# A change to a kernel

A Trainium2 kernel in raw Bass. Each change is traced through the code before it is run; then its result is given, and at the end why.

## The inputs

From the reference program:

~~~python
kernel_name = 'mk_gnn_resnorm_d2_gnn_r32_2594b8'
~~~

The reference program's inputs, by name, type and shape:

~~~text
x: float32 [3125, 16]
src: int32 [103125]
dst: int32 [103125]
edge_attr_13: float32 [103125, 13]
L0_gnn_W1: float32 [16, 16]
L0_gnn_b1: float32 [16]
L0_gnn_W2: float32 [16, 16]
L0_gnn_b2: float32 [16]
L1_gnn_fnet_w1: float32 [13, 32]
L1_gnn_fnet_b1: float32 [32]
L1_gnn_fnet_w2: float32 [32, 256]
L1_gnn_fnet_b2: float32 [256]
L1_gnn_gru_w_ih: float32 [48, 16]
L1_gnn_gru_w_hh: float32 [48, 16]
L1_gnn_gru_b_ih: float32 [48]
L1_gnn_gru_b_hh: float32 [48]
~~~

## The kernel

This version passes the check below. Parts that the changes do not touch are left out, as marked.

~~~python
import concourse.bass as bass
from concourse import mybir
from contextlib import ExitStack
NODES, FEAT, EDGES, EDGE_FEAT, HIDDEN = 3125, 16, 103125, 13, 32
P = 125
NT = NODES // P
# ... lines 7 to 26 stand in the diff
    with ctx:
        def sb(name, shape, dt=f32):
            return ctx.enter_context(nc.sbuf_tensor(name, shape, dt))
# ... lines 30 to 38 stand in the diff
        first_f = sb("first_f", [CH + 1, CHUNKS])
        ident = sb("ident", [P, P])
# ... lines 41 to 75 stand in the diff
        inv_deg = sb("inv_deg", [P, NT, 1])
# ... lines 77 to 79 left out
        flag_f = sb("flag_f", [1, 1])
# ... lines 81 to 93 stand in the diff
        dst_ready = sem("dst_ready")
        bases_ready = sem("bases_ready")
        flags_sum = sem("flags_sum")
        flag_ready = sem("flag_ready")
        v_step = sem("v_step")
        onehot_ready = sem("onehot_ready")
# ... lines 100 to 109 stand in the diff
        placed = sem("placed")
        added = sem("added")
        mlp_done = sem("mlp_done")
        hidden_ready = sem("hidden_ready")
# ... lines 114 to 116 left out
        g_hidden_copied = sem("g_hidden_copied")
        g_transposed = sem("g_transposed")
        g_hidden_ready = sem("g_hidden_ready")
        g_weights = sem("g_weights")
        g_prod_ready = sem("g_prod_ready")
        g_msg_ready = sem("g_msg_ready")
# ... lines 123 to 125 left out
        table_ready = sem("table_ready")
# ... lines 127 to 131 left out
        node_free = sem("node_free")
# ... lines 133 to 136 left out
        sqrt_in = sem("sqrt_in")
# ... lines 138 to 167 stand in the diff
                      (bih[:, :], bih_in.to_broadcast([P, GATES])), (bhh[:, :], bhh_in.to_broadcast([P, GATES]))]
# ... lines 169 to 183 stand in the diff
            sp.wait_ge(out_stored, 16)
        @block.gpsimd
        def _(pool):
            pool.wait_ge(flag_ready, 1)
            general = pool.value_load(flag_i[0:1, 0:1], min_val=0, max_val=1)
# ... lines 189 to 204 stand in the diff
                        pool.wait_ge(g_idx_ready, t + (1 + (ph - 1) * TILES))
                        pool.sem_inc(gather_turn, 1)
                        pool.indirect_dma_start(
                            out=g_x[:, :], out_offset=None, in_=tables[ph],
                            in_offset=bass.IndirectOffsetOnAxis(ap=g_idx[:, 0:1], axis=0)
                        ).then_inc(g_gathered[ph], 16)
                pool.nop()
# ... lines 212 to 235 stand in the diff
                if ph == GRU1:
                    act.wait_ge(hidden_ready, CHUNKS)
                if ph > DEG:
                    act.wait_ge(table_turned, ph)
                    for b in range(7):
                        w = min(4, NT - 4 * b) * P
# ... lines 242 to 254 stand in the diff
                with act.Else():
                    if ph == GCN1:
                        steps(act, relu_hidden)
# ... lines 258 to 264 stand in the diff
                    nc.scalar.activation(gate_i[:, :, 0:32], gate_i[:, :, 0:32], ACT.Sigmoid).then_inc(rz_out, 1)
# ... lines 266 to 271 left out
        def _(dve):
            chained = [0]
            def link(ins):
                chained[0] += 1
                ins.then_inc(v_step, 1)
                dve.wait_ge(v_step, chained[0])
# ... lines 278 to 289 stand in the diff
            from_chunk = hidden[:, TILES:2 * TILES]
            for n0, n1, b in ((0, half, 0), (half, TILES, 1)):
# ... lines 292 to 294 left out
                last = nc.vector.tensor_tensor(from_chunk[:, n0:n1].rearrange("p (c j) -> p c j", j=CH),
# ... lines 296 to 311 left out
            link(nc.vector.tensor_scalar(flag_f[:, :], bank[3][0:1, 0:1], 0.5, None, ALU.is_ge))
# ... lines 313 to 339 stand in the diff
                link(nc.vector.tensor_reduce(stat[:, :, :], y[:, :, :], AX.X, ALU.add))
# ... lines 341 to 344 left out
                nc.vector.tensor_scalar(var[:, :, :], var[:, :, :], 1.0 / FEAT, 1e-5, ALU.mult, ALU.add).then_inc(sqrt_in, 1)
                dve.wait_ge(sqrt_out, turn)
                link(nc.vector.reciprocal(var[:, :, :], var[:, :, :]))
                return nc.vector.tensor_tensor(to, y[:, :, :], var[:, :, :].to_broadcast([P, NT, FEAT]), ALU.mult)
# ... lines 349 to 376 stand in the diff
                        dve.wait_ge(mlp_done, CHUNKS)
                    with dve.Fori(0, TILES) as t:
                        if ph > DEG:
                            dve.wait_ge(g_blocks, t + (1 + ph * TILES))
# ... lines 381 to 387 stand in the diff
                                                           dst_f[:, ds(t, 1)], ALU.add, ALU.is_equal)
                        last.then_inc(g_wide_ready, 1)
                        if ph > DEG:
# ... lines 391 to 401 stand in the diff
                            part = acc[:, b * BLK:(b + 1) * BLK]
                            last = nc.vector.tensor_tensor(part, part, bank[b][0:FEAT, 0:BLK], ALU.add)
                        last.then_inc(g_added, 1)
                    dve.wait_ge(g_added, 1 + (ph + 1) * TILES)
                dve.nop().then_inc(node_free, 1)
                dve.wait_ge(node_sums, ph + 1)
                if ph == DEG:
                    count = bank[7][0:P, 0:NT * FEAT].rearrange("p (t f) -> p t f", f=FEAT)[:, :, 0:1]
                    nc.vector.tensor_scalar(stat[:, :, :], count, 1.0, None, ALU.max)
                    nc.vector.tensor_scalar(var[:, :, :], count, 1.0, None, ALU.add).then_inc(sqrt_in, 1)
                    dve.wait_ge(sqrt_out, 1)
                    link(nc.vector.reciprocal(dinv[:, :, :], var[:, :, :]))
                    link(nc.vector.reciprocal(inv_deg[:, :, :], stat[:, :, :]))
# ... lines 415 to 420 stand in the diff
                    link(nc.vector.tensor_tensor(y[:, :, :], y[:, :, :], gb[ph - GCN1][:, :].rearrange("p (o f) -> p o f", o=1)
                                                 .to_broadcast([P, NT, FEAT]), ALU.add))
                    dve.wait_ge(table_stored, 16 * ph)
                    dve.wait_ge(table_turned, ph)
                    if ph == GCN1:
                        link(nc.vector.tensor_scalar(y[:, :, :], y[:, :, :], 0.0, None, ALU.max))
                        nc.vector.tensor_tensor(table[:, :, :], y[:, :, :], dinv[:, :, :].to_broadcast([P, NT, FEAT]),
                                                ALU.mult).then_inc(table_ready, 1)
                    else:
# ... lines 430 to 435 stand in the diff
                    def bias(ap, w):
                        return ap.rearrange("p (o g) -> p o g", o=1).to_broadcast([P, NT, w])
                    for b in range(3):
# ... lines 439 to 442 left out
                        last = nc.vector.tensor_tensor(gate_h[:, t0:t1, :], bank[3 + b][0:P, 0:w].rearrange("p (t g) -> p t g", g=GATES),
# ... lines 444 to 446 left out
                    nc.vector.tensor_tensor(gate_i[:, :, 0:32], gate_i[:, :, 0:32], gate_h[:, :, 0:32], ALU.add).then_inc(rz_in, 1)
                    dve.wait_ge(rz_out, ph - GRU1 + 1)
                    link(nc.vector.tensor_tensor(gate_n[:, :, 0:16], gate_i[:, :, 0:16], gate_h[:, :, 32:48], ALU.mult))
                    nc.vector.tensor_tensor(gate_n[:, :, 0:16], gate_n[:, :, 0:16], gate_i[:, :, 32:48], ALU.add).then_inc(n_in, 1)
# ... lines 451 to 454 left out
                    if ph == GRU1:
# ... lines 456 to 461 stand in the diff
                        nc.vector.tensor_copy(y[:, :, :], z[:, :, :]).then_inc(out_ready, 1)
        @block.tensor
        def _(pe):
            mm = nc.tensor.matmul
            pe.wait_ge(dst_ready, 1)
            pe.wait_ge(consts_in, 16 * (N_CONSTS + 1))
# ... lines 468 to 470 left out
            mm(bank[2][0:SLOTS, 0:CHUNKS], slot_matrix[:, :], first_f[:, :], start=True, stop=True).then_inc(bases_ready, 1)
            pe.wait_ge(flags_sum, 1)
            mm(bank[3][0:1, 0:1], stat[:, 0, :], ones[:, 0:1], start=True, stop=True).then_inc(flags_sum, 1)
# ... lines 474 to 495 stand in the diff
                for j in range(CH):
                    if ph >= GRU1:
                        win = xwin[s][:, j * 128:(j + 1) * 128].rearrange("p (n i) -> p n i", i=FEAT)
                        for q in range(4):
# ... lines 500 to 511 stand in the diff
                    part = sums_sb[s][:, :].rearrange("p (m r) -> p r m", r=4)
                    for r in range(4):
                        mm(to, part[:, r, :], w2q[:, r, :], start=(r == 0), stop=False)
                    mm(to, xsum_sb[s][:, :], b2m[:, :], start=False, stop=True).then_inc(slotted, 1)
                else:
                    mm(to, xsum_sb[s][:, :], ident[0:FEAT, 0:FEAT], start=True, stop=True).then_inc(slotted, 1)
# ... lines 518 to 534 stand in the diff
                    for t in range(NT):
                        last = mm(bank[t // 4][0:FEAT, (t % 4) * P:(t % 4 + 1) * P], table[:, t, :], ident[:, :],
                                  start=True, stop=True)
# ... lines 538 to 571 stand in the diff
                        what = ones[:, 0:FEAT] if ph == DEG else g_x[:, :] if ph <= GCN2 else g_msg[:, :]
                        pe.wait_ge(g_wide_ready, t + (1 + ph * TILES))
                        pe.wait_ge(g_added, t + (1 + ph * TILES))
                        for b in range(BLOCKS):
                            last = mm(bank[b][0:FEAT, 0:BLK], what, wide[:, b * BLK:(b + 1) * BLK], start=True, stop=True)
                        last.then_inc(g_blocks, 1)
                pe.nop()
                pe.wait_ge(node_free, ph + 1)
                if ph == DEG:
                    for t in range(NT):
                        last = mm(bank[7][0:P, t * FEAT:(t + 1) * FEAT], acc_view(t), ident[0:FEAT, 0:FEAT], start=True, stop=True)
                    last.then_inc(node_sums, 1)
                elif ph <= GCN2:
# ... lines 585 to 597 stand in the diff
    import concourse.bacc as bacc
    from concourse.bass_utils import run_bass_kernel_spmd
    def flat(name, shape):
        return np.ascontiguousarray(np.asarray(inputs[name]).reshape(shape))
    def turned(name, shape):
        return np.ascontiguousarray(np.asarray(inputs[name]).reshape(shape).T)
    slot_matrix = np.concatenate([np.kron(np.eye(CH), np.ones((1, WIN))), np.tile(np.arange(WIN), (1, CH))])
# ... lines 605 to 611 stand in the diff
        "gw1": flat("L0_gnn_W1", (FEAT, FEAT)), "gb1": flat("L0_gnn_b1", (1, FEAT)),
# ... lines 613 to 617 left out
        "iota": np.tile(np.arange(BLK, dtype=np.float32), (P, 1)),
# ... lines 619 to 627 left out
~~~

## The check

Each version is built for the chip and then run in the instruction-level simulator with its race detector on. The run must end, and the outputs must be finite and agree with the reference within bounds. A version can fail by a data race, a semaphore race, a deadlock, NaN or inf, wrong values, a read of memory that it has not written, or a refusal by the build. The simulator fills memory that was never written with NaN and refuses most reads of bytes that still belong to an earlier tile.

## Change 1, to the kernel above

~~~diff
--- before.py
+++ after.py
@@ -7,20 +7,25 @@
 TILES = EDGES // P
 CH = 11
 CHUNKS = TILES // CH
+POOL_T = 5
+PE_T = CH - POOL_T
+KEYS = 5
+EC = PE_T * P
 WIN = 8
 SLOTS = CH * WIN
 SPAN = 64
 BLK = 456
 BLOCKS = 7
 ACCW = BLK * BLOCKS
+BASE, TURN = 32, 64
 GATES = 3 * FEAT
 CW = CH * HIDDEN
 XW = CH * WIN * FEAT
-PAIRS = 34
+QUADS = 17
 DEG, GCN1, GCN2, GRU1, GRU2 = range(5)
-def gnn_kernel(nc, x_in, src_in, dst_in, first_in, edge_t, w1_in, b1_in, gw1_in, gb1_in, gw2_in, gb2_in,
+def gnn_kernel(nc, x_in, src_in, src_flat, keys_in, dst_in, first_in, edge_t, w1_in, b1_in, gw1_in, gb1_in, gw2_in, gb2_in,
                w2_in, b2_in, wih_t, whh_t, bih_in, bhh_in, ident_in, iota_in, slot_in, out):
-    f32, i32 = mybir.dt.float32, mybir.dt.int32
+    f32, i32, bf16, f16 = mybir.dt.float32, mybir.dt.int32, mybir.dt.bfloat16, mybir.dt.float16
     ALU, ACT, AX = mybir.AluOpType, mybir.ActivationFunctionType, mybir.AxisListType
     ds = bass.ds
     ctx = ExitStack()
@@ -30,9 +35,8 @@
         def sem(name):
             return ctx.enter_context(nc.semaphore(name))
         src_i = sb("src_i", [P, TILES], i32)
-        dst_i = sb("dst_i", [P, TILES], i32)
         dst_f = sb("dst_f", [P, TILES])
-        onehot = sb("onehot", [P, TILES, WIN])
+        onehot = sb("onehot", [P, TILES, WIN], bf16)
         hidden = sb("hidden", [P, TILES * HIDDEN])
         slot_node = sb("slot_node", [SLOTS, CHUNKS])
         first_i = sb("first_i", [CH, CHUNKS], i32)
@@ -41,35 +45,49 @@
         iota = sb("iota", [P, BLK])
         slot_matrix = sb("slot_matrix", [CH + 1, SLOTS])
         ones = sb("ones", [P, P])
+        ones_half = sb("ones_half", [P, FEAT], bf16)
         w1b1 = sb("w1b1", [EDGE_FEAT + 1, HIDDEN])
         w2q = sb("w2q", [128, 4, FEAT])
         b2m = sb("b2m", [FEAT, FEAT])
         w2row = sb("w2row", [HIDDEN, FEAT * FEAT])
-        b2row = sb("b2row", [1, FEAT * FEAT])
         gw = [sb("gw1", [FEAT, FEAT]), sb("gw2", [FEAT, FEAT])]
         gb = [sb("gb1", [P, FEAT]), sb("gb2", [P, FEAT])]
         wih = sb("wih", [FEAT, GATES])
-        whh = sb("whh", [FEAT, GATES])
+        whh = sb("whh", [TURN + FEAT, GATES])[TURN:TURN + FEAT, :]
+        gw_self = [sb(f"gw_self{k}", [TURN + FEAT, FEAT])[TURN:TURN + FEAT, :] for k in range(2)]
         bih = sb("bih", [P, GATES])
         bhh = sb("bhh", [P, GATES])
-        idx = [sb(f"idx{s}", [P, CH], i32) for s in range(2)]
-        xsrc = [sb(f"xsrc{s}", [P, CH, FEAT]) for s in range(2)]
+        keys = sb("keys", [P, KEYS])
+        low_hot = sb("low_hot", [P, TILES, KEYS], bf16)
+        idx = [sb(f"idx{s}", [P, POOL_T], i32) for s in range(4)]
+        xsrc = [sb(f"xsrc{s}", [P, CH, FEAT]) for s in range(4)]
+        key_row = [sb(f"key_row{s}", [P, EC], f16) for s in range(4)]
+        key_hot = [sb(f"key_hot{s}", [P, KEYS, EC], bf16) for s in range(2)]
+        window = [sb(f"window{s}", [P, SLOTS]) for s in range(2)]
         hidden_ring = [sb(f"hidden_ring{s}", [P, CW]) for s in range(2)]
         sums_sb = [sb(f"sums_sb{s}", [128, CW]) for s in range(2)]
         xsum_sb = [sb(f"xsum_sb{s}", [FEAT, SLOTS]) for s in range(2)]
         slots_sb = [sb(f"slots_sb{s}", [SLOTS, FEAT]) for s in range(2)]
         place = [sb(f"place{s}", [SLOTS, SPAN]) for s in range(2)]
+        dst_i = hidden[:, 6 * TILES:7 * TILES].bitcast(i32)
+        low_f, key_f, key_p = (hidden[:, k * TILES:(k + 1) * TILES] for k in (2, 3, 4))
+        key_f16 = hidden[:, 5 * TILES:6 * TILES].bitcast(f16)[:, 0:TILES]
         scratch = sb("scratch", [P, 3 * NT * GATES])
         edges_sb = [scratch[0:EDGE_FEAT + 1, s * CH * P:(s + 1) * CH * P] for s in range(2)]
         xwin = [scratch[:, s * XW:(s + 1) * XW] for s in range(2)]
         wide = scratch[:, 0:ACCW]
         gate_i, gate_h, gate_n = (scratch[:, k * NT * GATES:(k + 1) * NT * GATES]
                                   .rearrange("p (t g) -> p t g", g=GATES) for k in range(3))
-        acc = sb("acc", [FEAT, ACCW])
-        table_t = sb("table_t", [FEAT, NODES])
+        rows = sb("rows", [TURN + FEAT, ACCW])
+        acc = rows[0:FEAT, :]
+        table_t = rows[TURN:TURN + FEAT, 0:NODES]
+        first_dst = rows[BASE:BASE + 1, 0:TILES].bitcast(i32)
+        b2row = rows[BASE:BASE + 1, TILES:TILES + FEAT * FEAT]
         x0 = sb("x0", [P, NT, FEAT])
         x1 = sb("x1", [P, NT, FEAT])
         table = sb("table", [P, NT, FEAT])
+        parts = sb("parts", [P, 3, NT, FEAT], bf16)
+        picked = sb("picked", [P, PE_T, KEYS, FEAT])
         y = sb("y", [P, NT, FEAT])
         z = sb("z", [P, NT, FEAT])
         dinv = sb("dinv", [P, NT, 1])
@@ -81,13 +99,15 @@
         flag_i = sb("flag_i", [1, 1], i32)
         g_idx = sb("g_idx", [P, 1], i32)
         g_x = sb("g_x", [P, FEAT])
-        g_hidden = sb("g_hidden", [P, HIDDEN])
-        g_hidden_t = sb("g_hidden_t", [HIDDEN, P])
-        g_prod = sb("g_prod", [P, FEAT, FEAT])
+        g_hidden = hidden_ring[1][:, 0:HIDDEN]
+        g_hidden_t = hidden_ring[0][0:HIDDEN, 0:P]
+        g_prod = picked[:, :, :, :].rearrange("p j b f -> p (j b) f")[:, 0:FEAT, :]
         g_msg = sb("g_msg", [P, FEAT])
         bank = [ctx.enter_context(nc.psum_tensor(f"bank{i}", [128, 512], f32)) for i in range(8)]
-        sum_bank, slot_bank, place_bank, mlp_bank = bank[0:2], bank[2:4], bank[4:6], bank[6:8]
+        sum_bank, slot_bank, place_bank, pick_bank, mlp_bank = bank[0:2], bank[2:4], bank[4:6], bank[6], bank[7]
         tables = [None] + [nc.dram_tensor(f"table_dram{k}", [NODES, FEAT], f32).ap() for k in range(1, 5)]
+        keys_dram = nc.dram_tensor("keys_dram", [P, TILES], f16).ap()
+        keys_flat = keys_dram.rearrange("(o p) t -> o (p t)", o=1)
         ints_in = sem("ints_in")
         consts_in = sem("consts_in")
         edges_in = [sem(f"edges_in{s}") for s in range(2)]
@@ -100,10 +120,20 @@
         acc_zero = sem("acc_zero")
         idx_ready = sem("idx_ready")
         gather_turn = sem("gather_turn")
-        gathered = [None] + [[sem(f"gathered{k}_{s}") for s in range(2)] for k in range(1, 5)]
+        load_turn = sem("load_turn")
+        gathered = [None] + [[sem(f"gathered{k}_{s}") for s in range(4)] for k in range(1, 5)]
+        keys_made = sem("keys_made")
+        keys_stored = sem("keys_stored")
+        key_row_in = [sem(f"key_row_in{s}") for s in range(4)]
+        key_hot_ready = sem("key_hot_ready")
+        parts_ready = sem("parts_ready")
+        pick_done = sem("pick_done")
+        picked_low = sem("picked_low")
+        xsrc_ready = sem("xsrc_ready")
         xwin_ready = sem("xwin_ready")
         place_ready = sem("place_ready")
         summed = sem("summed")
+        window_copied = sem("window_copied")
         xsum_copied = sem("xsum_copied")
         slotted = sem("slotted")
         slots_copied = sem("slots_copied")
@@ -138,30 +168,38 @@
         sqrt_out = sem("sqrt_out")
         out_ready = sem("out_ready")
         out_stored = sem("out_stored")
-        N_CONSTS = 20
+        N_CONSTS = 23
+        SLOT_USES = [len(range(r, CHUNKS, 4)) for r in range(4)]
         ROOTS = (DEG, GCN2, GRU2)
         def steps(eng, step):
-            for c in range(5):
-                step(c, c % 2)
-            with eng.Fori(0, PAIRS) as i:
-                step(i * 2 + 5, 1)
-                step(i * 2 + 6, 0)
-            for c in (73, 74):
-                step(c, c % 2)
+            for c in range(4):
+                step(c, c % 2, c % 4, c // 4 + 1)
+            with eng.Fori(0, QUADS) as i:
+                for k in range(4, 8):
+                    step(i * 4 + k, k % 2, k % 4, i + (k // 4 + 1))
+            for c in (72, 73, 74):
+                step(c, c % 2, c % 4, c // 4 + 1)
+        def later(c, n):
+            return not isinstance(c, int) or c >= n
+        def within(c, ahead):
+            return not isinstance(c, int) or c + ahead < CHUNKS
         def acc_view(t):
             return acc[:, 0:NODES].rearrange("f (p t) -> f t p", t=NT)[:, t, :]
         block = ctx.enter_context(nc.Block())
         @block.sync
         def _(sp):
-            sp.dma_start(dst_i[:, :], dst_in).then_inc(ints_in, 16)
+            sp.dma_start(dst_i, dst_in).then_inc(ints_in, 16)
             sp.dma_start(first_i[:, :], first_in).then_inc(ints_in, 16)
+            sp.dma_start(first_dst, dst_in[0:1, :]).then_inc(ints_in, 16)
             sp.dma_start(src_i[:, :], src_in).then_inc(ints_in, 16)
-            loads = [(ident[:, :], ident_in), (iota[:, :], iota_in), (slot_matrix[:, :], slot_in),
+            sp.dma_start(low_f.bitcast(i32), src_flat).then_inc(ints_in, 16)
+            loads = [(ident[:, :], ident_in), (iota[:, :], iota_in), (keys[:, :], keys_in), (slot_matrix[:, :], slot_in),
                      (x0[:, :, :], x_in.rearrange("(p t) f -> p t f", t=NT)),
                      (w1b1[0:EDGE_FEAT, :], w1_in), (w1b1[EDGE_FEAT:EDGE_FEAT + 1, :], b1_in),
-                     (b2m[:, :], b2_in.rearrange("a (i o) -> (a i) o", o=FEAT)), (b2row[:, :], b2_in),
+                     (b2m[:, :], b2_in.rearrange("a (i o) -> (a i) o", o=FEAT)), (b2row, b2_in),
                      (w2row[:, :], w2_in), (gw[0][:, :], gw1_in), (gw[1][:, :], gw2_in),
-                     (wih[:, :], wih_t), (whh[:, :], whh_t)]
+                     (wih[:, :], wih_t), (whh, whh_t),
+                     (gw_self[0], gw1_in), (gw_self[1], gw2_in)]
             loads += [(w2q[q * HIDDEN:(q + 1) * HIDDEN, :, :],
                        w2_in[:, q * 64:(q + 1) * 64].rearrange("k (i o) -> k i o", o=FEAT)) for q in range(4)]
             loads += [(gb[0][:, :], gb1_in.to_broadcast([P, FEAT])), (gb[1][:, :], gb2_in.to_broadcast([P, FEAT])),
@@ -169,15 +207,38 @@
             assert len(loads) == N_CONSTS + 1
             for to, what in loads:
                 sp.dma_start(to, what).then_inc(consts_in, 16)
+            sp.wait_ge(keys_made, 1)
+            sp.dma_start(keys_dram, key_f16).then_inc(keys_stored, 16)
+            sp.wait_ge(keys_stored, 16)
+            def load_keys(ph, c, r):
+                if later(c, 4):
+                    sp.wait_ge(key_hot_ready, c + ((ph - GCN1) * CHUNKS - 3))
+                    sp.sem_inc(load_turn, 1)
+                sp.dma_start(key_row[r][:, :], keys_flat[:, ds(c * (CH * P) + POOL_T * P, EC)].to_broadcast([P, EC])
+                             ).then_inc(key_row_in[r], 16)
             def load_edges(c, s):
-                if not isinstance(c, int) or c >= 2:
+                if later(c, 2):
                     sp.wait_ge(mlp_done, c - 1)
+                    sp.sem_inc(load_turn, 1)
                 sp.dma_start(edges_sb[s][0:EDGE_FEAT, :], edge_t[:, ds(c * (CH * P), CH * P)]).then_inc(edges_in[s], 16)
+            sp.wait_ge(flag_ready, 1)
+            general = sp.value_load(flag_i[0:1, 0:1], min_val=0, max_val=1)
             for k in range(1, 5):
                 sp.wait_ge(table_ready, k)
                 sp.dma_start(tables[k].rearrange("(p t) f -> p t f", t=NT), table[:, :, :]).then_inc(table_stored, 16)
-                if k == GCN1:
-                    steps(sp, load_edges)
+                def step(c, s, r, n):
+                    if within(c, 2):
+                        load_keys(k, c + 2, (r + 2) % 4)
+                    if k == GCN1:
+                        load_edges(c, s)
+                with sp.If(general < 1):
+                    load_keys(k, 0, 0)
+                    load_keys(k, 1, 1)
+                    steps(sp, step)
+                with sp.Else():
+                    if k == GCN1:
+                        steps(sp, lambda c, s, r, n: load_edges(c, s))
+                sp.nop()
             sp.wait_ge(table_stored, 64)
             sp.wait_ge(out_ready, 1)
             sp.dma_start(out.rearrange("(p t) f -> p t f", t=NT), y[:, :, :]).then_inc(out_stored, 16)
@@ -189,16 +250,16 @@
             for ph in range(GCN1, GRU2 + 1):
                 pool.wait_ge(table_stored, 16 * ph)
                 with pool.If(general < 1):
-                    def gather(c, s):
+                    def gather(c, s, r, n):
                         pool.wait_ge(idx_ready, c + (1 + (ph - 1) * CHUNKS))
-                        if not isinstance(c, int) or c >= 2:
-                            pool.wait_ge(summed, c + (ph * CHUNKS - 1))
+                        if later(c, 4):
+                            pool.wait_ge(summed, c + (ph * CHUNKS - 3))
                         pool.sem_inc(gather_turn, 1)
-                        for j in range(CH):
+                        for j in range(POOL_T):
                             pool.indirect_dma_start(
-                                out=xsrc[s][:, j, :], out_offset=None, in_=tables[ph],
-                                in_offset=bass.IndirectOffsetOnAxis(ap=idx[s][:, j:j + 1], axis=0)
-                            ).then_inc(gathered[ph][s], 16)
+                                out=xsrc[r][:, j, :], out_offset=None, in_=tables[ph],
+                                in_offset=bass.IndirectOffsetOnAxis(ap=idx[r][:, j:j + 1], axis=0)
+                            ).then_inc(gathered[ph][r], 16)
                     steps(pool, gather)
                 with pool.Else():
                     with pool.Fori(0, TILES) as t:
@@ -212,24 +273,30 @@
         @block.scalar
         def _(act):
             act.wait_ge(flag_ready, 1)
+            act.wait_ge(onehot_ready, 1)
             general = act.value_load(flag_i[0:1, 0:1], min_val=0, max_val=1)
-            def relu_hidden(c, s):
+            def relu_hidden(c, s, r, n):
                 act.wait_ge(mlp_done, c + 1)
-                nc.scalar.activation(hidden[:, ds(c * CW, CW)], mlp_bank[s][0:P, 0:CW], ACT.Relu).then_inc(hidden_ready, 1)
+                nc.scalar.activation(hidden[:, ds(c * CW, CW)], mlp_bank[0:P, 0:CW], ACT.Relu).then_inc(hidden_ready, 1)
             def copy_hidden(ph, c, s):
-                if not isinstance(c, int) or c >= 2:
+                if later(c, 2):
                     act.wait_ge(summed, c + (ph * CHUNKS - 1))
                 nc.scalar.activation(hidden_ring[s][:, :], hidden[:, ds(c * CW, CW)], ACT.Copy).then_inc(hidden_copied, 1)
+            def copy_window(ph, c, s):
+                if later(c, 2):
+                    act.wait_ge(summed, c + (ph * CHUNKS - 1))
+                nc.scalar.activation(window[s][:, :].rearrange("p (j n) -> p j n", n=WIN), onehot[:, ds(c * CH, CH), :], ACT.Copy
+                                     ).then_inc(window_copied, 1)
             def copy_sums(ph, c, s):
                 act.wait_ge(summed, c + (1 + ph * CHUNKS))
-                if not isinstance(c, int) or c >= 2:
+                if later(c, 2):
                     act.wait_ge(slotted, c + (ph * CHUNKS - 1))
                 if ph >= GRU1:
                     nc.scalar.activation(sums_sb[s][:, :], sum_bank[s][:, 0:CW], ACT.Copy)
                 nc.scalar.activation(xsum_sb[s][:, :], sum_bank[s][0:FEAT, CW:CW + SLOTS], ACT.Copy).then_inc(xsum_copied, 1)
             def copy_slots(ph, c, s):
                 act.wait_ge(slotted, c + (1 + ph * CHUNKS))
-                if not isinstance(c, int) or c >= 2:
+                if later(c, 2):
                     act.wait_ge(placed, c + (ph * CHUNKS - 1))
                 nc.scalar.activation(slots_sb[s][:, :], slot_bank[s][0:SLOTS, 0:FEAT], ACT.Copy).then_inc(slots_copied, 1)
             for ph in range(DEG, GRU2 + 1):
@@ -242,13 +309,15 @@
                         last = nc.scalar.activation(table_t[:, 4 * b * P:4 * b * P + w], bank[b][0:FEAT, 0:w], ACT.Copy)
                     last.then_inc(table_t_ready, 1)
                 with act.If(general < 1):
-                    def step(c, s):
+                    def step(c, s, r, n):
                         if ph == GCN1:
-                            relu_hidden(c, s)
+                            relu_hidden(c, s, r, n)
+                        if ph > DEG:
+                            copy_window(ph, c, s)
                         if ph >= GRU1:
                             copy_hidden(ph, c, s)
                         copy_sums(ph, c, s)
-                        if not isinstance(c, int) or c >= 1:
+                        if later(c, 1):
                             copy_slots(ph, c - 1, 1 - s)
                     steps(act, step)
                     copy_slots(ph, CHUNKS - 1, 0)
@@ -258,7 +327,7 @@
                     if ph >= GRU1:
                         with act.Fori(0, TILES) as t:
                             act.wait_ge(g_transposed, t + (2 + (ph - GRU1) * TILES))
-                            nc.scalar.activation(g_hidden_t[:, :], bank[7][0:HIDDEN, 256:256 + P], ACT.Copy).then_inc(g_hidden_ready, 1)
+                            nc.scalar.activation(g_hidden_t, bank[7][0:HIDDEN, 256:256 + P], ACT.Copy).then_inc(g_hidden_ready, 1)
                 act.nop()
                 if ph >= GRU1:
                     act.wait_ge(rz_in, ph - GRU1 + 1)
@@ -278,12 +347,24 @@
             for free in (g_blocks, g_added, g_transposed, g_prod_ready):
                 dve.sem_inc(free, 1)
             nc.vector.memset(ones[:, :], 1.0)
+            nc.vector.memset(ones_half[:, :], 1.0)
             link(nc.vector.memset(first_f[:, :], 1.0))
-            dve.wait_ge(ints_in, 48)
+            dve.wait_ge(ints_in, 80)
             nc.vector.tensor_copy(first_f[0:CH, :], first_i[:, :])
-            nc.vector.tensor_copy(dst_f[:, :], dst_i[:, :]).then_inc(dst_ready, 1)
+            nc.vector.tensor_copy(dst_f[:, :], dst_i).then_inc(dst_ready, 1)
             dve.wait_ge(dst_ready, 1)
             dve.wait_ge(consts_in, 16 * (N_CONSTS + 1))
+            for src, twice in ((low_f.bitcast(i32), key_f), (src_i[:, :], key_p)):
+                link(nc.vector.tensor_copy(twice, src))
+                link(nc.vector.tensor_scalar(twice, twice, -2.0, 1.0 / KEYS, ALU.add, ALU.mult))
+                link(nc.vector.tensor_scalar(twice, twice, 12582912.0, None, ALU.add))
+                link(nc.vector.tensor_scalar(twice, twice, -12582912.0, None, ALU.add))
+            nc.vector.tensor_copy(key_f16, key_f).then_inc(keys_made, 1)
+            link(nc.vector.tensor_copy(low_f, src_i[:, :]))
+            link(nc.vector.scalar_tensor_tensor(low_f, key_p, -float(KEYS), low_f, ALU.mult, ALU.add))
+            link(nc.vector.tensor_tensor(low_hot[:, :, :], low_f.rearrange("p (t o) -> p t o", o=1).to_broadcast([P, TILES, KEYS]),
+                                         iota[:, 0:KEYS].rearrange("p (o w) -> p o w", o=1).to_broadcast([P, TILES, KEYS]),
+                                         ALU.is_equal))
             dve.wait_ge(bases_ready, 1)
             half = 35 * CH
             rel = hidden[:, 0:TILES]
@@ -313,27 +394,59 @@
             link(nc.vector.tensor_copy(flag_i[:, :], flag_f[:, :]))
             dve.nop().then_inc(flag_ready, 1)
             general = dve.value_load(flag_i[0:1, 0:1], min_val=0, max_val=1)
-            def add_placed(ph, c, s):
-                first = dve.value_load(dst_i[0:1, ds(c * CH, 1) if not isinstance(c, int) else slice(c * CH, c * CH + 1)],
-                                       min_val=0, max_val=NODES - 1)
+            def window_first(c):
+                return dve.value_load(first_dst[0:1, ds(c * CH, 1)], min_val=0, max_val=NODES - 1)
+            def add_placed(ph, c, s, first):
                 dve.wait_ge(placed, c + (1 + ph * CHUNKS))
-                if not isinstance(c, int) or c >= 1:
+                if later(c, 1):
                     dve.wait_ge(added, c + ph * CHUNKS)
-                window = acc[:, ds(first, SPAN)]
-                nc.vector.tensor_tensor(window, window, place_bank[s][0:FEAT, 0:SPAN], ALU.add).then_inc(added, 1)
+                nodes = acc[:, ds(first, SPAN)]
+                nc.vector.tensor_tensor(nodes, nodes, place_bank[s][0:FEAT, 0:SPAN], ALU.add).then_inc(added, 1)
+            def take_idx(ph, c, r, n):
+                if later(c, 4):
+                    dve.wait_ge(gathered[ph][r], (n - 1) * (16 * POOL_T))
+                nc.vector.tensor_copy(idx[r][:, :], src_i[:, ds(c * CH, POOL_T)]).then_inc(idx_ready, 1)
+            def make_key_hot(ph, c, s, r, n):
+                dve.wait_ge(key_row_in[r], (n + (ph - GCN1) * SLOT_USES[r]) * 16)
+                if later(c, 2):
+                    dve.wait_ge(pick_done, c + ((ph - GCN1) * CHUNKS - 1))
+                for a in range(KEYS):
+                    last = nc.vector.tensor_scalar(key_hot[s][:, a, :], key_row[r][:, :], keys[:, a:a + 1], None, ALU.is_equal)
+                last.then_inc(key_hot_ready, 1)
+            def pick_low(ph, c, r):
+                dve.wait_ge(pick_done, c + (1 + (ph - GCN1) * CHUNKS))
+                if later(c, 4):
+                    dve.wait_ge(summed, c + (ph * CHUNKS - 3))
+                if later(c, 1):
+                    dve.wait_ge(xsrc_ready, c + (ph - GCN1) * CHUNKS)
+                nc.vector.tensor_tensor(
+                    picked[:, :, :, :].rearrange("p j b f -> p (j b) f"),
+                    pick_bank[0:P, 0:PE_T * KEYS * FEAT].rearrange("p (m f) -> p m f", f=FEAT),
+                    low_hot[:, ds(c * CH + POOL_T, PE_T), :].rearrange("p j (b o) -> p (j b) o", o=1)
+                    .to_broadcast([P, PE_T * KEYS, FEAT]), ALU.mult).then_inc(picked_low, 1)
+                dve.wait_ge(picked_low, c + (1 + (ph - GCN1) * CHUNKS))
+                nc.vector.tensor_reduce(xsrc[r][:, POOL_T:CH, :], picked[:, :, :, :].rearrange("p j b f -> p j f b"),
+                                        AX.X, ALU.add).then_inc(xsrc_ready, 1)
+            def split_table():
+                link(nc.vector.tensor_copy(parts[:, 0, :, :], table[:, :, :]))
+                link(nc.vector.tensor_tensor(z[:, :, :], table[:, :, :], parts[:, 0, :, :], ALU.subtract))
+                link(nc.vector.tensor_copy(parts[:, 1, :, :], z[:, :, :]))
+                link(nc.vector.tensor_tensor(z[:, :, :], z[:, :, :], parts[:, 1, :, :], ALU.subtract))
+                nc.vector.tensor_copy(parts[:, 2, :, :], z[:, :, :]).then_inc(parts_ready, 1)
             def make_place(ph, c, s):
-                if not isinstance(c, int) or c >= 2:
+                if later(c, 2):
                     dve.wait_ge(placed, c + (ph * CHUNKS - 1))
                 nc.vector.tensor_scalar(place[s][:, :], iota[0:SLOTS, 0:SPAN], slot_node[:, ds(c, 1)], None,
                                         ALU.is_equal).then_inc(place_ready, 1)
-            def widen(ph, c, s, users):
-                dve.wait_ge(gathered[ph][s], users * (16 * CH))
+            def widen(ph, c, s, r, n):
+                dve.wait_ge(gathered[ph][r], n * (16 * POOL_T))
                 if ph >= GRU1:
-                    if not isinstance(c, int) or c >= 2:
+                    dve.wait_ge(xsrc_ready, c + (1 + (ph - GCN1) * CHUNKS))
+                    if later(c, 2):
                         dve.wait_ge(summed, c + (ph * CHUNKS - 1))
                     nc.vector.tensor_tensor(
                         xwin[s].rearrange("p (j n i) -> p j n i", n=WIN, i=FEAT),
-                        xsrc[s][:, :, :].rearrange("p j (o i) -> p j o i", o=1).to_broadcast([P, CH, WIN, FEAT]),
+                        xsrc[r][:, :, :].rearrange("p j (o i) -> p j o i", o=1).to_broadcast([P, CH, WIN, FEAT]),
                         onehot[:, ds(c * CH, CH), :].rearrange("p j (n o) -> p j n o", o=1).to_broadcast([P, CH, WIN, FEAT]),
                         ALU.mult).then_inc(xwin_ready, 1)
             def normalise(to, turn):
@@ -349,28 +462,29 @@
             for ph in range(DEG, GRU2 + 1):
                 link(nc.vector.memset(acc[:, :], 0.0))
                 with dve.If(general < 1):
-                    def step(c, s, users):
+                    def step(c, s, r, n):
+                        if ph > DEG and within(c, 2):
+                            make_key_hot(ph, c + 2, s, (r + 2) % 4, n + (r + 2) // 4)
+                        if later(c, 2):
+                            first = window_first(c - 2)
                         if ph > DEG:
-                            if c is not None and not (isinstance(c, int) and c == CHUNKS - 1):
-                                other = users - 1 if s == 0 else users
-                                if not isinstance(c, int) or c >= 1:
-                                    dve.wait_ge(gathered[ph][1 - s], other * (16 * CH))
-                                nc.vector.tensor_copy(idx[1 - s][:, :], src_i[:, ds(c * CH + CH, CH)]).then_inc(idx_ready, 1)
-                            widen(ph, c, s, users)
+                            if within(c, 3):
+                                take_idx(ph, c + 3, (r + 3) % 4, n + (r + 3) // 4)
+                            widen(ph, c, s, r, n)
                         make_place(ph, c, s)
-                        if not isinstance(c, int) or c >= 2:
-                            add_placed(ph, c - 2, s)
+                        if later(c, 2):
+                            add_placed(ph, c - 2, s, first)
+                        if ph > DEG and within(c, 1):
+                            pick_low(ph, c + 1, (r + 1) % 4)
                     if ph > DEG:
-                        nc.vector.tensor_copy(idx[0][:, :], src_i[:, 0:CH]).then_inc(idx_ready, 1)
-                    for c in range(5):
-                        step(c, c % 2, c // 2 + 1)
-                    with dve.Fori(0, PAIRS) as i:
-                        step(i * 2 + 5, 1, i + 3)
-                        step(i * 2 + 6, 0, i + 4)
+                        for c in range(3):
+                            take_idx(ph, c, c, 1)
+                        make_key_hot(ph, 0, 0, 0, 1)
+                        make_key_hot(ph, 1, 1, 1, 1)
+                        pick_low(ph, 0, 0)
+                    steps(dve, step)
                     for c in (73, 74):
-                        step(c, c % 2, c // 2 + 1)
-                    add_placed(ph, 73, 1)
-                    add_placed(ph, 74, 0)
+                        add_placed(ph, c, c % 2, window_first(c))
                     dve.wait_ge(added, (ph + 1) * CHUNKS)
                 with dve.Else():
                     if ph == GCN1:
@@ -381,7 +495,7 @@
                             nc.vector.tensor_copy(g_idx[:, :], src_i[:, ds(t, 1)]).then_inc(g_idx_ready, 1)
                         if ph >= GRU1:
                             dve.wait_ge(g_transposed, t + (1 + (ph - GRU1) * TILES))
-                            nc.vector.tensor_copy(g_hidden[:, :], hidden[:, ds(t * HIDDEN, HIDDEN)]).then_inc(g_hidden_copied, 1)
+                            nc.vector.tensor_copy(g_hidden, hidden[:, ds(t * HIDDEN, HIDDEN)]).then_inc(g_hidden_copied, 1)
                         dve.wait_ge(g_blocks, t + (1 + ph * TILES))
                         for b in range(BLOCKS):
                             last = nc.vector.tensor_scalar(wide[:, b * BLK:(b + 1) * BLK], iota[:, :], float(b * BLK),
@@ -391,11 +505,11 @@
                             dve.wait_ge(g_gathered[ph], t * 16 + 16)
                         if ph >= GRU1:
                             dve.wait_ge(g_weights, t + (1 + (ph - GRU1) * TILES))
-                            nc.vector.tensor_tensor(g_prod[:, :, :], bank[7][0:P, 0:FEAT * FEAT].rearrange("p (i o) -> p i o", o=FEAT),
+                            nc.vector.tensor_tensor(g_prod, bank[7][0:P, 0:FEAT * FEAT].rearrange("p (i o) -> p i o", o=FEAT),
                                                     g_x[:, :].rearrange("p (i o) -> p i o", o=1).to_broadcast([P, FEAT, FEAT]),
                                                     ALU.mult).then_inc(g_prod_ready, 1)
                             dve.wait_ge(g_prod_ready, t + (2 + (ph - GRU1) * TILES))
-                            nc.vector.tensor_reduce(g_msg[:, :], g_prod[:, :, :].rearrange("p i o -> p o i"), AX.X, ALU.add).then_inc(g_msg_ready, 1)
+                            nc.vector.tensor_reduce(g_msg[:, :], g_prod.rearrange("p i o -> p o i"), AX.X, ALU.add).then_inc(g_msg_ready, 1)
                         dve.wait_ge(g_blocks, t + (2 + ph * TILES))
                         dve.wait_ge(g_added, t + (1 + ph * TILES))
                         for b in range(BLOCKS):
@@ -415,6 +529,8 @@
                     link(nc.vector.memset(scratch[0:EDGE_FEAT + 1, 0:2 * CH * P], 1.0))
                     nc.vector.tensor_tensor(table[:, :, :], x0[:, :, :], dinv[:, :, :].to_broadcast([P, NT, FEAT]),
                                             ALU.mult).then_inc(table_ready, 1)
+                    dve.wait_ge(table_ready, 1)
+                    split_table()
                 elif ph <= GCN2:
                     conv = bank[7][0:P, 0:NT * FEAT].rearrange("p (t f) -> p t f", f=FEAT)
                     link(nc.vector.tensor_tensor(y[:, :, :], conv, dinv[:, :, :].to_broadcast([P, NT, FEAT]), ALU.mult))
@@ -430,6 +546,8 @@
                         link(nc.vector.tensor_tensor(y[:, :, :], y[:, :, :], x0[:, :, :], ALU.add))
                         link(normalise(x1[:, :, :], 2))
                         nc.vector.tensor_copy(table[:, :, :], x1[:, :, :]).then_inc(table_ready, 1)
+                    dve.wait_ge(table_ready, ph + 1)
+                    split_table()
                 else:
                     def wide3(ap, w):
                         return ap.to_broadcast([P, NT, w])
@@ -456,6 +574,8 @@
                         dve.wait_ge(table_stored, 16 * ph)
                         dve.wait_ge(table_turned, ph)
                         nc.vector.tensor_copy(table[:, :, :], y[:, :, :]).then_inc(table_ready, 1)
+                        dve.wait_ge(table_ready, ph + 1)
+                        split_table()
                     else:
                         link(nc.vector.tensor_tensor(y[:, :, :], y[:, :, :], x1[:, :, :], ALU.add))
                         link(normalise(z[:, :, :], 3))
@@ -474,22 +594,35 @@
             pe.wait_ge(flag_ready, 1)
             general = pe.value_load(flag_i[0:1, 0:1], min_val=0, max_val=1)
             pe.wait_ge(onehot_ready, 1)
-            def edge_mlp(c, s, users):
-                pe.wait_ge(edges_in[s], users * 16)
-                if not isinstance(c, int) or c >= 2:
-                    pe.wait_ge(hidden_ready, c - 1)
+            def edge_mlp(c, s, r, n):
+                pe.wait_ge(edges_in[s], (n * 2 - 1 + r // 2) * 16)
+                if later(c, 1):
+                    pe.wait_ge(hidden_ready, c)
                 for j in range(CH):
-                    last = mm(mlp_bank[s][0:P, j * HIDDEN:(j + 1) * HIDDEN], edges_sb[s][:, j * P:(j + 1) * P],
+                    last = mm(mlp_bank[0:P, j * HIDDEN:(j + 1) * HIDDEN], edges_sb[s][:, j * P:(j + 1) * P],
                               w1b1[:, :], start=True, stop=True)
                 last.then_inc(mlp_done, 1)
-            def window_sums(ph, c, s, users):
-                if not isinstance(c, int) or c >= 2:
+            def pick(ph, c, s):
+                pe.wait_ge(key_hot_ready, c + (1 + (ph - GCN1) * CHUNKS))
+                if later(c, 1):
+                    pe.wait_ge(picked_low, c + (ph - GCN1) * CHUNKS)
+                for j in range(PE_T):
+                    to = pick_bank[0:P, j * KEYS * FEAT:(j + 1) * KEYS * FEAT]
+                    for a in range(KEYS):
+                        for k in range(3):
+                            last = mm(to, key_hot[s][:, a, j * P:(j + 1) * P], parts[:, k, a * KEYS:(a + 1) * KEYS, :],
+                                      start=(a == 0 and k == 0), stop=(a == KEYS - 1 and k == 2))
+                last.then_inc(pick_done, 1)
+            def window_sums(ph, c, s, r, n):
+                if later(c, 2):
                     pe.wait_ge(xsum_copied, c + (ph * CHUNKS - 1))
                 if ph == DEG:
-                    mm(sum_bank[s][0:FEAT, CW:CW + SLOTS], ones[:, 0:FEAT], onehot[:, ds(c * CH, CH), :],
+                    mm(sum_bank[s][0:FEAT, CW:CW + SLOTS], ones_half[:, :], onehot[:, ds(c * CH, CH), :],
                        start=True, stop=True).then_inc(summed, 1)
                     return
-                pe.wait_ge(gathered[ph][s], users * (16 * CH))
+                pe.wait_ge(gathered[ph][r], n * (16 * POOL_T))
+                pe.wait_ge(window_copied, c + (1 + (ph - GCN1) * CHUNKS))
+                pe.wait_ge(xsrc_ready, c + (1 + (ph - GCN1) * CHUNKS))
                 if ph >= GRU1:
                     pe.wait_ge(xwin_ready, c + (1 + (ph - GRU1) * CHUNKS))
                     pe.wait_ge(hidden_copied, c + (1 + (ph - GRU1) * CHUNKS))
@@ -500,12 +633,12 @@
                             mm(sum_bank[s][q * 32:(q + 1) * 32, j * 32:(j + 1) * 32],
                                hidden_ring[s][:, j * HIDDEN:(j + 1) * HIDDEN], win[:, :, q * 4:(q + 1) * 4],
                                start=True, stop=True, tile_position=(0, 32 * q))
-                    last = mm(sum_bank[s][0:FEAT, CW + j * WIN:CW + (j + 1) * WIN], xsrc[s][:, j, :],
-                              onehot[:, ds(c * CH + j, 1), :], start=True, stop=True)
+                    last = mm(sum_bank[s][0:FEAT, CW + j * WIN:CW + (j + 1) * WIN], xsrc[r][:, j, :],
+                              window[s][:, j * WIN:(j + 1) * WIN], start=True, stop=True)
                 last.then_inc(summed, 1)
             def slot_sums(ph, c, s):
                 pe.wait_ge(xsum_copied, c + (1 + ph * CHUNKS))
-                if not isinstance(c, int) or c >= 2:
+                if later(c, 2):
                     pe.wait_ge(slots_copied, c + (ph * CHUNKS - 1))
                 to = slot_bank[s][0:SLOTS, 0:FEAT]
                 if ph >= GRU1:
@@ -518,17 +651,9 @@
             def place_slots(ph, c, s):
                 pe.wait_ge(slots_copied, c + (1 + ph * CHUNKS))
                 pe.wait_ge(place_ready, c + (1 + ph * CHUNKS))
-                if not isinstance(c, int) or c >= 2:
+                if later(c, 2):
                     pe.wait_ge(added, c + (ph * CHUNKS - 1))
                 mm(place_bank[s][0:FEAT, 0:SPAN], slots_sb[s][:, :], place[s][:, :], start=True, stop=True).then_inc(placed, 1)
-            def pe_steps(step):
-                for c in range(5):
-                    step(c, c % 2, c // 2 + 1)
-                with pe.Fori(0, PAIRS) as i:
-                    step(i * 2 + 5, 1, i + 3)
-                    step(i * 2 + 6, 0, i + 4)
-                for c in (73, 74):
-                    step(c, c % 2, c // 2 + 1)
             for ph in range(DEG, GRU2 + 1):
                 if ph > DEG:
                     pe.wait_ge(table_ready, ph)
@@ -538,34 +663,39 @@
                     last.then_inc(table_turned, 1)
                     pe.wait_ge(table_t_ready, ph)
                 with pe.If(general < 1):
-                    def step(c, s, users):
+                    def step(c, s, r, n):
+                        if ph > DEG and within(c, 1):
+                            pick(ph, c + 1, 1 - s)
                         if ph == GCN1:
-                            edge_mlp(c, s, users)
-                        window_sums(ph, c, s, users)
-                        if not isinstance(c, int) or c >= 1:
+                            edge_mlp(c, s, r, n)
+                        window_sums(ph, c, s, r, n)
+                        if later(c, 1):
                             slot_sums(ph, c - 1, 1 - s)
-                        if not isinstance(c, int) or c >= 2:
+                        if later(c, 2):
                             place_slots(ph, c - 2, s)
                     if ph == GRU1:
                         pe.wait_ge(hidden_ready, CHUNKS)
-                    pe_steps(step)
+                    if ph > DEG:
+                        pe.wait_ge(parts_ready, ph)
+                        pick(ph, 0, 0)
+                    steps(pe, step)
                     slot_sums(ph, 74, 0)
                     place_slots(ph, 73, 1)
                     place_slots(ph, 74, 0)
                 with pe.Else():
                     if ph == GCN1:
-                        pe_steps(edge_mlp)
+                        steps(pe, edge_mlp)
                         pe.wait_ge(hidden_ready, CHUNKS)
                     with pe.Fori(0, TILES) as t:
                         if ph >= GRU1:
                             pe.wait_ge(g_prod_ready, t + (1 + (ph - GRU1) * TILES))
                             pe.wait_ge(g_hidden_copied, t + (1 + (ph - GRU1) * TILES))
-                            mm(bank[7][0:HIDDEN, 256:256 + P], g_hidden[:, :], ident[:, :],
+                            mm(bank[7][0:HIDDEN, 256:256 + P], g_hidden, ident[:, :],
                                start=True, stop=True).then_inc(g_transposed, 1)
                             pe.wait_ge(g_hidden_ready, t + (1 + (ph - GRU1) * TILES))
                             weights = bank[7][0:P, 0:FEAT * FEAT]
-                            mm(weights, g_hidden_t[:, :], w2row[:, :], start=True, stop=False)
-                            mm(weights, ones[0:1, :], b2row[:, :], start=False, stop=True).then_inc(g_weights, 1)
+                            mm(weights, g_hidden_t, w2row[:, :], start=True, stop=False)
+                            mm(weights, ones[BASE:BASE + 1, :], b2row, start=False, stop=True).then_inc(g_weights, 1)
                             pe.wait_ge(g_msg_ready, t + (1 + (ph - GRU1) * TILES))
                         if ph > DEG:
                             pe.wait_ge(g_gathered[ph], t * 16 + 16)
@@ -585,13 +715,13 @@
                     for t in range(NT):
                         to = bank[7][0:P, t * FEAT:(t + 1) * FEAT]
                         mm(to, acc_view(t), gw[ph - GCN1][:, :], start=True, stop=False)
-                        last = mm(to, table_t[:, t * P:(t + 1) * P], gw[ph - GCN1][:, :], start=False, stop=True)
+                        last = mm(to, table_t[:, t * P:(t + 1) * P], gw_self[ph - GCN1], start=False, stop=True)
                     last.then_inc(node_sums, 1)
                 else:
                     for t in range(NT):
                         at = slice((t % 10) * GATES, (t % 10 + 1) * GATES)
                         mm(bank[t // 10][0:P, at], acc_view(t), wih[:, :], start=True, stop=True)
-                        last = mm(bank[3 + t // 10][0:P, at], table_t[:, t * P:(t + 1) * P], whh[:, :], start=True, stop=True)
+                        last = mm(bank[3 + t // 10][0:P, at], table_t[:, t * P:(t + 1) * P], whh, start=True, stop=True)
                     last.then_inc(node_sums, 1)
 def kernel(**inputs):
     import numpy as np
@@ -605,7 +735,8 @@
     slot_matrix[0] -= 1
     arrays = {
         "x": flat("x", (NODES, FEAT)),
-        "src": turned("src", (TILES, P)), "dst": turned("dst", (TILES, P)),
+        "src": turned("src", (TILES, P)), "src_flat": flat("src", (P, TILES)),
+        "keys": np.arange(P * KEYS, dtype=np.float32).reshape(P, KEYS), "dst": turned("dst", (TILES, P)),
         "first": np.ascontiguousarray(np.asarray(inputs["dst"])[::P].reshape(CHUNKS, CH).T),
         "edge_t": turned("edge_attr_13", (EDGES, EDGE_FEAT)),
         "w1": flat("L1_gnn_fnet_w1", (EDGE_FEAT, HIDDEN)), "b1": flat("L1_gnn_fnet_b1", (1, HIDDEN)),
~~~

### Trace

1. Hunks in order.
- Constants: `POOL_T` 5, `PE_T` 6, `KEYS` 5, `EC` 750, `BASE` 32, `TURN` 64, `QUADS` 17. `TILES` = 825, `CHUNKS` = 75.
- SBUF: `onehot` becomes bf16; `dst_i`, `low_f`, `key_f`, `key_p`, `key_f16` alias `hidden`; `idx`, `xsrc` become rings of 4; new `key_row`, `key_hot`, `window`, `low_hot`, `parts`, `picked`.
- `rows` holds `acc` (partitions 0 to 15), `first_dst` and `b2row` (32), `table_t` (64 to 79); `whh`, `gw_self` start at 64.
- PSUM: `pick_bank` = bank 6, a single `mlp_bank` = bank 7.
- New semaphores; `N_CONSTS` 23; `steps` unrolled by four.
- SP: two more integer loads, key store and loads. Pool: 5 gathers per chunk.
- ACT: `copy_window`, a wait on `onehot_ready`.
- DVE: key arithmetic, `take_idx`, `make_key_hot`, `pick_low`, `split_table`.
- PE: `pick`, new waits, node matmuls that use `gw_self` and `whh`.
- Host: `src_flat`, `keys`.

2. Counts. `ints_in` now has five DMAs, 80, matching `dve.wait_ge(ints_in, 80)`. The first list of `loads` has 16 entries, plus 4 of `w2q`, plus 4 broadcasts: 24 = `N_CONSTS + 1`. `steps` covers 0 to 3, then `i * 4 + k` gives 4 to 71, then 72 to 74; `n` = c // 4 + 1 in all three parts. `SLOT_USES` = [19, 19, 19, 18]. In the loop `within` is always true; the largest look-ahead is 71 + 3 = 74, in range.

3. Space, bytes per partition. `src_i` 3300, `dst_f` 3300, `onehot` 13200, `hidden` 105600, `scratch` 14400, `rows` 12768, `key_hot` 15000, `key_row` 6000, `low_hot` 8250, `x0`, `x1`, `table`, `y`, `z` 8000, `parts` 2400, `picked` 1920, `xsrc` 2816, `hidden_ring` 2816, `sums_sb` 2816: 202586. Smaller ones: `iota` 1824, `w2row` 1024, `slot_node`, `first_i`, `first_f` 900, `ident` and `ones` 1000, `window` 704, `xsum_sb` 704, `place` 512, `slot_matrix` 352, four GRU tensors 768, `gw`, `gb`, `gw_self` 384, `w2q` 256, `w1b1` 128, `slots_sb` 128, `g_x`, `g_msg`, `b2m` 192, `idx` 80, four statistics 400, the rest about 64: 9420. Total about 212006. The Trainium skill, SBUF — State Buffer, gives about 208 KiB usable. Roughly 800 bytes remain for alignment and the unprinted lines 77 to 79: tight, but inside.

4. Key values. For integer v, (v − 2)/5 has fractional parts −0.4 to 0.4 about v // 5, so adding and subtracting 12582912 rounds to v // 5, at most 624, exact in f16. `keys[p, a]` = 5p + a. Node = 25p + t, so key = 5p + t // 5 and low = t % 5. `pick` multiplies `key_hot[s][:, a, ...]` by `parts[:, k, a * KEYS:(a + 1) * KEYS, :]`, which selects rows t = 5a to 5a + 4; `low_hot` then selects one. `src_flat` stored through `keys_dram` and read by `keys_flat` is in edge order, and the offset `c * (CH * P) + POOL_T * P` is tile 5 of the chunk. Three bf16 parts keep fp32 accuracy. `pick_bank` uses 480 of 512 columns. The arithmetic agrees with a gather.

5. Aliases in `hidden`. Is `key_f16` overwritten while SP stores it? It lies in columns 4125 to 4949; `rel` and `from_chunk` use 0 to 1649. `relu_hidden` reaches those columns only after `mlp_done`, which needs `load_edges`, issued after `sp.wait_ge(keys_stored, 16)`. `dst_i` is read before `dst_ready`. `key_f` and `key_p` are chained by `link`; the unlinked `tensor_copy(key_f16, key_f)` is followed by writes to other columns.

6. Key ring. `load_keys` for chunk c ≥ 4 waits for `key_hot_ready` ≥ c − 3, the reader of chunk c − 4 in the same slot. For chunks 0 to 3 of a later phase, `table_ready` k follows all DVE reads. `make_key_hot` at step c = 2 builds chunk 4: slot 0, n = 2, wait 32; in GCN2 chunk 3 waits (1 + 18) · 16. Its overwrite of `key_hot[s]` waits for `pick_done` of chunk c − 2. `pick` for chunk c waits for `picked_low` ≥ c before rewriting bank 6.

7. Cycles? DVE step c needs pick c (issued in PE step c − 1), `placed` c − 2 (PE step c) and pick c + 1 (PE step c). PE step c needs `key_hot` c + 1 and `picked_low` c, both from DVE step c − 1, `xwin_ready` c, which precedes `add_placed` in DVE step c, and `added` c − 4. The Pool gather c needs `idx_ready` from DVE step c − 3 and `summed` c − 4. ACT step c runs relu, `copy_window`, then `copy_sums`, each after what PE has already issued. `edge_mlp` waits 16, 16, 32, 32, 48 for c = 0 to 4, the number of loads per slot. Every wait can be met.

8. GRU node matmuls. `wih` products go to banks 0 to 2 from partitions 0 to 15, `whh` products to banks 3 to 5 from partitions 64 to 79. The banks differ, so these pairs share nothing.

9. GCN node matmuls, `elif ph <= GCN2`:
`mm(to, acc_view(t), gw[ph - GCN1][:, :], start=True, stop=False)`
`last = mm(to, table_t[:, t * P:(t + 1) * P], gw_self[ph - GCN1], start=False, stop=True)`
Both write `bank[7][0:P, t * FEAT:(t + 1) * FEAT]`. Before the change both contracted over partitions 0 to 15. Now the first reads partitions 0 to 15 and the second 64 to 79, with K = 16. The Trainium skill, TensorE: Matmul & The Clock Gate, says the row tile follows the operands' start partition and that small-K matmuls in distinct row groups run concurrently, a few nanoseconds apart. So these are row tiles 0 and 64.

10. Does anything order them? No wait stands between the two `mm` calls, nor between the second of trip t and the first of trip t + 1; only `last.then_inc(node_sums, 1)` follows t = 24. At t = 0 both write columns 0 to 15 of bank 7, all four quadrants, 16 fp32 columns. The Trainium skill, PSUM — Partial Sum Buffer, says different row tiles may not access one bank at once, that software must synchronise them, and that such a pair raised the collision error at four or more columns. In-order start and finish does not prevent the overlap. This is a PSUM bank conflict in GCN1, on either branch of `general`.

11. The `Else` path has the same shape: `ones[BASE:BASE + 1, :]` at row tile 32 accumulates into `weights` after a matmul at row tile 0. It comes later and only when `general` is 1.

12. Weighing. Counts, values, aliases and wait chains close. Space is narrow, and a refusal by the build would come first, but the sum stays under the limit. The unsynchronised pair of row tiles on bank 7 is issued on every schedule at the end of GCN1, and is forecast as the first failure, reported as a race.

Verdict before the run: it fails with a data race (chance of passing: 42 in 100).

### Result

The version failed with a data race.

~~~text
PsumBankConflict: PSUM bank conflict (core 0): PE WRITE(bank7) and the earlier PE WRITE(bank7) both use PSUM bank 7, partitions 0-31, and nothing orders them: the earlier instruction is PE instruction #8830 and engine PE is only synchronized with PE instructions through #8829. PSUM collision: two Tensor Engine matmuls from different row tiles (stationary operands at SBUF partitions 0 and 64, tiling mode 32x128) write the same PSUM bank quadrant (partitions 0-124 and 0-124) without ordering. The PE array runs different row tiles of one tiling mode concurrently; on trn2 this is NRT error 1004 (PSUM_COLLISION) at 4 or more fp32 columns per matmul and silently wrong sums at 1-2 columns.
Prior Instruction I-7358 :  PE Matmult wait:S[node_free]>=2 out=[dt.float32@bank7_set:[[512, 125], [1, 16]]] in=[dt.float32@gw1_set:[[16, 16], [1, 16]], dt.float32@rows_set:[[3192, 16], [25, 125]]] start_tensor_calc=True stop_tensor_calc=False tile_size=(32, 128) tile_position=(0, 0) 
Current Instruction I-7359 :  PE Matmult out=[dt.float32@bank7_set:[[512, 125], [1, 16]]] in=[dt.float32@gw_self0_set+1024:[[16, 16], [1, 16]], dt.float32@rows_set+204288:[[3192, 16], [1, 125]]] start_tensor_calc=False stop_tensor_calc=True tile_size=(32, 128) tile_position=(64, 0) 
~~~

## Trying a fix

Step 10 found this fault: I-7358 is the `acc_view(t)` matmul at partition 0 and I-7359 the `gw_self` matmul at 64, both on bank 7. Here, on bank 7, each change of row tile needs a completion wait or an explicit drain, between trips also, and so does step 11's `b2row` matmul.

~~~diff
--- before.py
+++ after.py
@@ -149,4 +149,6 @@
         g_hidden_ready = sem("g_hidden_ready")
         g_weights = sem("g_weights")
+        row_turn = sem("row_turn")
+        g_row_turn = sem("g_row_turn")
         g_prod_ready = sem("g_prod_ready")
         g_msg_ready = sem("g_msg_ready")
@@ -695,5 +697,6 @@
                             pe.wait_ge(g_hidden_ready, t + (1 + (ph - GRU1) * TILES))
                             weights = bank[7][0:P, 0:FEAT * FEAT]
-                            mm(weights, g_hidden_t, w2row[:, :], start=True, stop=False)
+                            mm(weights, g_hidden_t, w2row[:, :], start=True, stop=False).then_inc(g_row_turn, 1)
+                            pe.wait_ge(g_row_turn, t + (1 + (ph - GRU1) * TILES))
                             mm(weights, ones[BASE:BASE + 1, :], b2row, start=False, stop=True).then_inc(g_weights, 1)
                             pe.wait_ge(g_msg_ready, t + (1 + (ph - GRU1) * TILES))
@@ -715,6 +718,12 @@
                     for t in range(NT):
                         to = bank[7][0:P, t * FEAT:(t + 1) * FEAT]
-                        mm(to, acc_view(t), gw[ph - GCN1][:, :], start=True, stop=False)
+                        turns = (ph - GCN1) * (2 * NT - 1) + 2 * t
+                        if t > 0:
+                            pe.wait_ge(row_turn, turns)
+                        mm(to, acc_view(t), gw[ph - GCN1][:, :], start=True, stop=False).then_inc(row_turn, 1)
+                        pe.wait_ge(row_turn, turns + 1)
                         last = mm(to, table_t[:, t * P:(t + 1) * P], gw_self[ph - GCN1], start=False, stop=True)
+                        if t < NT - 1:
+                            last.then_inc(row_turn, 1)
                     last.then_inc(node_sums, 1)
                 else:
~~~

Every switch between row tiles 0 and 64 on bank 7 now waits for the earlier matmul. A phase adds 2 * 25 - 1 = 49 to `row_turn`, so GCN2 starts at 49; the last matmul keeps only `node_sums`. No SBUF is added, only two semaphores. The GRU pairs use separate banks. The remaining risk is a fault in GCN2 or the GRU phases, which the stopped run never reached. Chance of passing: 82 in 100.

The patched version passed the check.

The pass confirms that the waits on `row_turn` close the GCN pair and that no later fault shows on the path taken; the patched version was not run on a chip. The patch cures the fault and gives up the overlap of neighbouring row tiles. The `g_row_turn` hunk sits in the `Else` branch, likely not run with these inputs, so it is not proven. The printed code shows no further place to mend.

## Why change 1 failed

The rule is on the page that step 10 cites: different row tiles may not access one bank at the same time, and software must order them. Before the change `table_t` and `gw` both began at partition 0, as `acc` did, so both matmuls of a pair were in one row tile and queue order was enough. A chip would be harmed too: that page measured error 1004 at four or more columns, and these write 16.

The trace in hindsight. Steps 9 and 10 decided it, and they hold.

Step 3 could not size the unprinted lines 77 to 79, and it counted four statistics although only the declarations of `dinv` and `inv_deg` are printed. The build accepted the kernel, so the space doubt is settled. Step 5 rested partly on the unprinted lines 292 to 294 and 296 to 311.

Step 11 names a second fault of the same kind. The patched version puts a wait there too, but the branch is likely not run with these inputs, so neither the fault nor its repair was shown by a run.

To carry over. When a change moves a matmul's operands to another start partition, list the neighbouring matmuls that write the same PSUM bank and quadrant. If their row tiles now differ within one tiling mode, they need separate banks or quadrants, one row tile again, or a wait or an explicit drain between them.
